# A change to a kernel

A Trainium2 kernel in raw Bass. Each change is traced through the code before it is run; then its result is given, and at the end why.

## The inputs

From the reference program:

~~~python
kernel_name = 'mk_gnn_ffn_d2_gnn_r16_4bb171'
~~~

The reference program's inputs, by name, type and shape:

~~~text
x: float32 [6250, 256]
src: int32 [100000]
dst: int32 [100000]
edge_attr_4: float32 [100000, 4]
edge_weight: float32 [100000]
L0_gnn_W1: float32 [256, 512]
L0_gnn_b1: float32 [512]
L0_gnn_W2: float32 [512, 256]
L0_gnn_b2: float32 [256]
L0_ffn_router_w: float32 [8, 256]
L0_ffn_w1: float32 [8, 256, 256]
L0_ffn_b1: float32 [8, 256]
L0_ffn_w2: float32 [8, 256, 256]
L0_ffn_b2: float32 [8, 256]
L1_gnn_mlp_w: float32 [5, 512, 256]
L1_gnn_mlp_b: float32 [5, 256]
L1_gnn_ew1: float32 [5, 1, 128]
L1_gnn_ew2: float32 [5, 3, 128]
L1_gnn_bn_g: float32 [5, 256]
L1_gnn_bn_b: float32 [5, 256]
L1_ffn_W_gat: float32 [256, 16]
L1_ffn_att_src: float32 [4, 4]
L1_ffn_att_dst: float32 [4, 4]
L1_ffn_b_gat: float32 [16]
L1_ffn_ln_gamma: float32 [16]
L1_ffn_ln_beta: float32 [16]
L1_ffn_W1: float32 [4, 256, 512]
L1_ffn_b1: float32 [4, 512]
L1_ffn_W2: float32 [4, 512, 256]
L1_ffn_b2: float32 [4, 256]
L1_ffn_edge_index: int32 [2, 65536]
~~~

## The kernel

This version passes the check below. Parts that the changes do not touch are left out, as marked.

~~~python
from contextlib import ExitStack
import concourse.bass as bass
from concourse import mybir
F32 = mybir.dt.float32
I32 = mybir.dt.int32
BF16 = mybir.dt.bfloat16
F16 = mybir.dt.float16
F32R = mybir.dt.float32r
ALU = mybir.AluOpType
ACT = mybir.ActivationFunctionType
AX = mybir.AxisListType
ds = bass.ds
P = 128
N, D = 6250, 256
NT = -(-N // P)
NP = NT * P
FB = D // P
# ... lines 18 to 24 left out
GT = 7
NG = NT // GT
GW = GT * P
# ... lines 28 to 35 left out
HX = HEADS * XD
XB = 8
LN_EPS = 1e-5
BN_EPS = 1e-5
BIG = 1e30
START = 1
# ... lines 42 to 53 left out
RA, RC, RD = 3, 6, 2
HW_N, HG = 20, 2
# ... lines 56 to 63 left out
NQ = LQ + HQ
# ... lines 65 to 79 left out
    return sum(pairs_in(n) for n in range(l))
def chunks_before(l):
    return sum(chunks_in(n) for n in range(l))
class Chain:
    def __init__(self, eng, sem, base=0):
        self.eng, self.sem, self.n = eng, sem, base
    def __call__(self, ins, wait=True):
        self.n = self.n + 1
        ins.then_inc(self.sem, 1)
        if wait:
            self.eng.wait_ge(self.sem, START + self.n)
def hold(eng):
    eng.nop(nofuse=True)
class Shared:
    pass
class Space:
    def __init__(self, nc, ctx, sems, name):
        self.nc, self.ctx, self.sems, self.name = nc, ctx, sems, name
    def sb(self, name, shape, dt=F32):
        return self.ctx.enter_context(self.nc.sbuf_tensor(f"{self.name}_{name}", shape, dt))[:]
    def ps(self, name, shape):
        return self.ctx.enter_context(self.nc.psum_tensor(f"{self.name}_{name}", shape, F32))[:]
    def sem(self, name, dma=False, pool_dma=False):
        handle = self.nc.alloc_semaphore(f"{self.name}_{name}")
        if not pool_dma:
            self.sems.append(handle)
        if not (dma or pool_dma):
            self.nc.sync.sem_inc(handle, START)
        return handle
class Sort:
    def __init__(self, sp, sh, T, nchunks, key, rec, row, cw, one, cuts=(), keys=NT, win=None):
        parts, self.one, self.keys = P, one, keys
        self.sh, self.parts, self.T, self.nchunks = sh, parts, T, nchunks
# ... lines 113 to 118 left out
        self.by = self.win
# ... lines 120 to 125 left out
        self.after = sp.sb("after", [lanes, nchunks])
# ... lines 127 to 133 left out
        self.link, self.summed, self.turned = sp.sem("link"), sp.sem("summed"), sp.sem("turned")
# ... lines 135 to 137 left out
        sh, parts = self.sh, self.parts
        link = Chain(dve, self.link)
# ... lines 140 to 147 left out
        before, keys = link.n, self.keys
# ... lines 149 to 158 left out
        link = Chain(dve, self.link, before + keys)
# ... lines 160 to 176 left out
        sh = self.sh
# ... lines 178 to 187 left out
        sh, parts, n_t, before = self.sh, self.parts, t1 - t0, link.n
# ... lines 189 to 215 left out
        link = Chain(dve, self.link, before + keys * per)
# ... lines 217 to 228 left out
        sh, parts = self.sh, self.parts
# ... lines 230 to 234 left out
        sh = self.sh
# ... lines 236 to 248 left out
        self.by, self.srcs = sp.sb("by", [P, T]), srcs
# ... lines 250 to 264 left out
        self.total, self.before = sp.sb("total", [P, 1]), self.sums[:, self.spare + 8:self.spare + 9]
# ... lines 266 to 272 left out
        sh, row = self.sh, slice(PAIR_ROW, PAIR_ROW + 1)
# ... lines 274 to 311 left out
        sh, keys, row = self.sh, self.keys, slice(PAIR_ROW, PAIR_ROW + 1)
        ends = self.ends[:, 1:keys + 1]
        last, cut, begin = (self.marks[:, n, :] for n in range(3))
# ... lines 315 to 377 left out
        nc.tensor.matmul(self.before, self.sh.below, self.total, start=True, stop=True).then_inc(self.ranked, 1)
        super().pe(nc, pe)
    def _tables_pe(self, nc, pe):
        sh = self.sh
# ... lines 382 to 401 left out
    def __init__(self, sp, T, row, rec, table, last_lanes=P):
        self.T, self.row, self.rec, self.table, self.last_lanes = T, row, rec, table, last_lanes
        self.written = [sp.sem(f"written{h}", pool_dma=True) for h in range(RINGS)]
# ... lines 405 to 430 left out
    def __init__(self, sp, nchunks, nodes, table, width, place=True):
        self.table, self.width = table, width
        self.turns = nchunks // SU
        self.nodes = nodes
        self.rows = [sp.sb(f"rows{s}", [P, U, width]) for s in range(S)] if place else None
        self.here = [sp.sem(f"here{s}", pool_dma=True) for s in range(S)]
        self.used = sp.sem("used")
# ... lines 438 to 448 left out
    def __init__(self, sp, sh, g, edges, cw, agg, agge=None, place=True, by=None):
        self.by = by
        self.sh, self.g, self.edges, self.cw, self.agg, self.agge = sh, g, edges, cw, agg, agge
        self.hot = [sp.sb(f"hot{s}", [P, U, P]) for s in range(S)] if place else None
        self.turns = g.turns
        self.hot_ready = sp.sem("hot_ready")
        self.bank = [sp.ps(f"bank{u}", [P, 512]) for u in range(U)]
        self.added = [sp.sem(f"added{u}") for u in range(U)]
        if agge is not None:
            self.edge_added = sp.sem("edge_added")
    def dve(self, nc, dve, it0, edge_terms, more_turns=0, more=None):
        turns = self.turns
        def turn(i, last):
            for s in range(S):
                if s + 1 < S:
                    self._matrices(nc, dve, it0 + i, i, s + 1, edge_terms)
                elif not last:
                    self._matrices(nc, dve, it0 + i + 1, i + 1, 0, edge_terms)
                self._sums(nc, dve, it0 + i, i, s, edge_terms)
# ... lines 468 to 520 left out
        self.flat, self.listed = flat, listed
# ... lines 522 to 526 left out
        self.raw = sp.sb("raw", [P, SU, RC])
        self.raw_here = [sp.sem(f"raw_here{s}", dma=True) for s in range(S)]
        self.landed, self.copied, self.attr_made = sp.sem("landed"), sp.sem("copied"), sp.sem("attr_made")
# ... lines 530 to 532 left out
    def dve(self, nc, dve, l, edge_terms, after_set):
        turns = self.turns_in(l)
        self._matrices(nc, dve, l, 0, 0, edge_terms)
        for i in range(turns):
            for s in range(S):
                if s + 1 < S:
                    self._matrices(nc, dve, l, i, s + 1, edge_terms)
                elif i + 1 < turns:
                    self._matrices(nc, dve, l, i + 1, 0, edge_terms)
                self._sums(nc, dve, pairs_before(l) // SU + i, i, s, edge_terms)
                after_set(i, s)
# ... lines 544 to 561 left out
        it = pairs_before(l) // SU + i
# ... lines 563 to 631 left out
        self.sh, self.table = sh, table
# ... lines 633 to 642 left out
        self.stored = [sp.sem(f"stored{j}", dma=True) for j in range(2)]
# ... lines 644 to 695 left out
    def sp(self, nc, sp):
        for w in range(HK):
            at = w // NT * GCODES
            sp.wait_ge(self.taken, START + w + 1)
            hold(sp)
            sp.dma_start(self.table[w % NT, :, at:at + GCODES], self.kept[w % 2]).then_inc(self.stored[w % 2], 16)
        for j in range(2):
            sp.wait_ge(self.stored[j], len(range(j, HK, 2)) * 16)
class Dense:
    SPAN = 2
    GROUPS = -(-NT // SPAN)
    UNITS = GROUPS * FB
    QUARTERS, SLOTS, RING = 4, 3, 4
    PER = HW_N // QUARTERS
    LOADS = GROUPS * QUARTERS
    OWN_LAST = (NP // HW - 1) * 5 // 4
    LOAD, SPLIT, BLOCKS, FIRST, LAG = OWN_LAST + 3, OWN_LAST + 8, OWN_LAST + 14, OWN_LAST + 16, 2
    SETS = LP // U - FIRST
# ... lines 714 to 717 left out
        self.sh, self.table, self.blocks, self.bank = sh, table, blocks, banks
# ... lines 719 to 723 left out
        self.slot = [flat[:, self.TABLE + j * self.SLOT:self.TABLE + (j + 1) * self.SLOT].bitcast(F16).rearrange(
            "p (w c) -> p w c", w=self.SPAN) for j in range(self.SLOTS)]
# ... lines 726 to 729 left out
        self.here = [sp.sem(f"dense_here{j}", dma=True) for j in range(self.SLOTS)]
# ... lines 731 to 810 left out
        groups = [g for g in range(self.GROUPS) if k == min(self.ended(g) + self.LAG, self.SETS - 1)]
# ... lines 812 to 824 left out
def group_rows(table, g):
    return table[ds(g * GW, GW), :].rearrange("(t p) d -> p t d", p=P)
class Grow:
# ... lines 828 to 830 left out
        self.sh, self.tok, self.x0, self.both, self.x2 = sh, sh.agg, x0, both, x2
        self.first, self.router, self.mixture = first, router, mixture
        self.w1, self.w2 = sp.sb("w1", [P, XB, FB, self.HB2 * P]), sp.sb("w2", [P, XB * self.HB2, D])
        self.b1, self.b2 = sp.sb("b1", [P, XB * self.HB2]), sp.sb("b2", [P, XB, D])
        weights = sp.sb("weights", [P, FB * self.HB1 * P + self.HB1 * D])
# ... lines 836 to 842 left out
        self.xn = spare(P, GT, D)
        self.c1, self.c2 = spare(P, self.HB1), spare(P, D)
        self.head = spare(P, FB, XB)
        self.logits, self.share = spare(P, NT, XB), spare(P, NT, XB)
        self.stats, self.mv = [spare(P, GT, 6) for _ in range(2)], [spare(P, GT, 2) for _ in range(2)]
        self.rstd = [spare(P, GT) for _ in range(2)]
        self.pre = [sp.ps(f"pre{j}", [P, 512])[:, 0:HW] for j in range(self.PRES)]
        banks = [sp.ps(f"y{j}", [P, 512]) for j in range(self.SLOTS2)]
        self.y, self.prod = [bank[:, 0:D] for bank in banks], banks[self.SLOTS2 - 1]
        self.turn = sp.ps("turn", [P, 512])[:, 0:D]
        self.first_here, self.head_here = sp.sem("first_here", dma=True), sp.sem("head_here", dma=True)
# ... lines 854 to 863 left out
        self.both_done, self.head_done, self.logit_kept = sp.sem("both_done"), sp.sem("head_done"), sp.sem("logit_kept")
        self.stated, self.aggred = sp.sem("stated"), sp.sem("aggred")
        self.var_done, self.root_done, self.inverted = sp.sem("var_done"), sp.sem("root_done"), sp.sem("inverted")
        self.xn_done, self.turned, self.kept = sp.sem("xn_done"), sp.sem("turned"), sp.sem("kept")
        self.link = sp.sem("link")
# ... lines 869 to 872 left out
        w1, b1, w2, b2 = self.first
# ... lines 874 to 883 left out
        w1, b1, w2, b2 = self.mixture
# ... lines 885 to 899 left out
        def load(g):
            sp.dma_start(self.acc2[g % 3], group_rows(self.both, g)).then_inc(self.base_here[g % 3], 16)
# ... lines 902 to 915 left out
        sh = self.sh
# ... lines 917 to 935 left out
        def turn(n):
            pe.wait_ge(self.xn_done, START + n + 1)
            if n:
                pe.wait_ge(self.kept, START + n)
            for f in range(FB):
                ins = nc.tensor.transpose(self.turn[:, f * P:(f + 1) * P], self.xn[:, n % GT, f * P:(f + 1) * P],
                                          sh.ident)
            ins.then_inc(self.turned, 1)
        def head(n):
            g, t = divmod(n, GT)
            pe.wait_ge(self.kept, START + n + 1)
            if t == 0 and g:
                pe.wait_ge(self.logit_kept, START + g)
            for f in range(FB):
                ins = nc.tensor.matmul(self.prod[:, t * 64:t * 64 + XB], self.tok[:, f, n * P:(n + 1) * P],
                                       self.head[:, f, :], start=(f == 0), stop=(f == FB - 1))
            ins.then_inc(self.head_done, 1)
# ... lines 953 to 1020 left out
        done, n = (self.y1, int(work / self.COST1)) if work < first else (self.y2, int((work - first) / self.COST2))
# ... lines 1022 to 1037 left out
        def keep(n):
            act.wait_ge(self.turned, START + n + 1)
            at = n % NT * P
            nc.scalar.copy(self.tok[:, :, at:at + P],
                           self.turn.rearrange("p (f n) -> p f n", f=FB)).then_inc(self.kept, 1)
# ... lines 1043 to 1092 left out
        stats, mv, rstd = self.stats[k % 2], self.mv[k % 2], self.rstd[k % 2]
# ... lines 1094 to 1102 left out
    def _normalise(self, nc, dve, k, x):
        mv, rstd = self.mv[k % 2], self.rstd[k % 2]
# ... lines 1105 to 1178 left out
class LastFfn:
    def __init__(self, sp, sh, tok, HB, w1, b1, w2, b2, share, base, out, parts, take):
        self.tok, self.HB, self.d, self.share, self.base, self.out = tok, HB, (w1, b1, w2, b2), share, base, out
# ... lines 1182 to 1184 left out
        self.w1, self.w2 = sp.sb("w1", [P, FB, HB * P]), sp.sb("w2", [P, HB, D])
        self.b1, self.b2 = sp.sb("b1", [P, HB]), sp.sb("b2", [P, D])
# ... lines 1187 to 1190 left out
        self.here, self.stored = ([sp.sem(f"{n}{j}", dma=True) for j in range(2)] for n in ("here", "stored"))
        self.pre_done, self.act_done, self.y_done = sp.sem("pre_done"), sp.sem("act_done"), sp.sem("y_done")
        self.y_used, self.part_added, self.link = sp.sem("y_used"), sp.sem("part_added"), sp.sem("link")
    def sp_load(self, nc, sp):
        w1, b1, w2, b2 = self.d
# ... lines 1196 to 1199 left out
    def sp(self, nc, sp):
        rows = self.out.shape[0] - (NG - 1) * GW
        whole, rest = rows // P, rows % P
        def load(g):
            j = g % 2
            if g > 1:
                sp.wait_ge(self.stored[j], g // 2 * 16)
            sp.dma_start(self.acc[j], group_rows(self.base, g)).then_inc(self.here[j], 16)
            for old, (table, _) in zip(self.old, self.parts):
                sp.dma_start(old[j], group_rows(table, g)).then_inc(self.here[j], 16)
# ... lines 1210 to 1218 left out
        sp.dma_start(self.out[at:at + whole * P, :].rearrange("(t p) d -> p t d", p=P),
                     self.acc[j][:, 0:whole, :]).then_inc(self.stored[j], 16)
        if rest:
            sp.dma_start(self.out[at + whole * P:at + rows, :],
                         self.acc[j][0:rest, whole, :]).then_inc(self.stored[j], 16)
        for k in range(2):
            sp.wait_ge(self.stored[k], (len(range(k, NG, 2)) + (1 if rest and k == j else 0)) * 16)
    def pe(self, nc, pe):
        HB = self.HB
# ... lines 1228 to 1254 left out
    def act(self, nc, act):
        act.wait_ge(self.loaded, 4 * 16)
        for g in range(NG):
            if g > 1:
                act.wait_ge(self.y_done, START + (g - 1) * GT)
            for b in range(self.HB):
                n = g * self.HB + b
                act.wait_ge(self.pre_done, START + n + 1)
                nc.scalar.activation(self.hid[g % 2][:, b, :].rearrange("p (m n) -> p m n", m=2),
                                     self.pre[n % 2][:, :, 0:HW], ACT.Gelu,
                                     bias=self.b1[:, b:b + 1]).then_inc(self.act_done, 1)
    def dve(self, nc, dve):
        terms = len(self.parts) + 1
        dve.wait_ge(self.loaded, 4 * 16)
        for g in range(NG):
            acc = self.acc[g % 2]
            dve.wait_ge(self.here[g % 2], (g // 2 + 1) * 16 * terms)
            for n in range(terms):
                for s in range(GT):
# ... lines 1274 to 1278 left out
                    else:
                        of, weight = self.b2, self.share[:, t, :]
                    nc.vector.scalar_tensor_tensor(a, of, weight, a, ALU.mult, ALU.add).then_inc(self.part_added, 1)
            for s in range(GT):
                a, t = acc[:, s, :], g * GT + s
                dve.wait_ge(self.part_added, START + ((g + 1) * terms - 1) * GT + s + 1)
                dve.wait_ge(self.y_done, START + t + 1)
# ... lines 1286 to 1369 stand in the diff
            hold(dve)
            for t in range(GT):
# ... lines 1372 to 1449 stand in the diff
    def __init__(self, sp, sh, win, rec, out):
        self.sh, self.win, self.rec, self.place, self.out = sh, win, rec, rec[:, :, 1], out
        bf = mybir.dt.bfloat16
        self.in_win = [sp.sb(f"in_win{j}", [P, self.COLS, NT], bf) for j in range(2)]
        self.in_place = [sp.sb(f"in_place{j}", [P, self.COLS, P], bf) for j in range(2)]
        self.away_win, self.away = sp.sb("away_win", [P, self.COLS, NT], bf), sp.sb("away", [P, self.COLS, P], bf)
        self.low, self.dinv = sp.sb("low", [NT, P]), sp.sb("dinv", [NT, P])
        bank = sp.ps("bank", [P, 512])
        self.deg, self.col = bank[0:NT, 0:P], bank[:, P:P + NT]
        self.squared, self.made, self.counted = sp.sem("squared"), sp.sem("made"), sp.sem("counted")
        self.floored, self.some_done, self.root_done = sp.sem("floored"), sp.sem("some_done"), sp.sem("root_done")
        self.inverted = sp.sem("inverted")
        self.dinv_done, self.turned = sp.sem("dinv_done"), sp.sem("turned")
        self.stored = sp.sem("stored", dma=True)
    def columns(self, i):
        return min(self.COLS, E1T - i * self.COLS)
    def dve_end(self, nc, dve):
        sh = self.sh
# ... lines 1468 to 1471 left out
        dve.wait_ge(self.root_done, START + 1)
        nc.vector.reciprocal(self.dinv, self.dinv).then_inc(self.inverted, 1)
# ... lines 1474 to 1476 left out
        dve.wait_ge(self.turned, START + 1)
# ... lines 1478 to 1485 left out
    def pe_end(self, nc, pe):
        pe.wait_ge(self.dinv_done, START + 1)
        nc.tensor.transpose(self.col, self.dinv, self.sh.ident[0:NT, 0:NT]).then_inc(self.turned, 1)
# ... lines 1489 to 1498 left out
        for to, away in ((self.in_win[j], self.away_win), (self.in_place[j], self.away)):
            ins = nc.scalar.activation(to[:, 0:n, :], away[:, 0:n, :], ACT.Relu, bias=self.sh.ones[:, 0:1], scale=-1.0)
        ins.then_inc(self.made, 1)
    def act(self, nc, act):
        for i in range(self.STEPS):
            self.act_step(nc, act, i)
        act.wait_ge(self.some_done, START + 1)
        nc.scalar.activation(self.dinv, self.dinv, ACT.Sqrt).then_inc(self.root_done, 1)
    def sp(self, nc, sp):
        sp.wait_ge(self.dinv_done, START + 1)
        sp.dma_start(self.out, self.dinv).then_inc(self.stored, 16)
        sp.wait_ge(self.stored, 16)
class LayerWeights:
    def __init__(self, sp, mlp_w, mlp_b, ew1, ew2, bn_g, bn_b):
        self.d = mlp_w, mlp_b, ew1, ew2, bn_g, bn_b
        self.w = sp.sb("w", [P, 2 * FB, D])
        self.ewt, self.b = sp.sb("ewt", [P, LAYERS, FB, 4]), sp.sb("b", [P, LAYERS * FB])
        self.bn_g, self.bn_b = (sp.sb(n, [P, LAYERS * FB]) for n in ("bn_g", "bn_b"))
        self.loaded, self.ew_clear = sp.sem("loaded", dma=True), sp.sem("ew_clear")
        self.w_here = sp.sem("w_here", dma=True)
# ... lines 1519 to 1521 left out
    def dve(self, nc, dve):
        nc.vector.memset(self.ewt, 0.0).then_inc(self.ew_clear, 1)
    def sp(self, nc, sp):
        mlp_w, mlp_b, ew1, ew2, bn_g, bn_b = self.d
        self.mix(sp, 0)
        for to, src in ((self.b, mlp_b), (self.bn_g, bn_g), (self.bn_b, bn_b)):
            sp.dma_start(to, src.rearrange("l (f p) -> p (l f)", p=P),
                         allow_slow_non_contiguous=True).then_inc(self.loaded, 16)
        sp.wait_ge(self.ew_clear, START + 1)
        hold(sp)
        sp.dma_start(self.ewt[:, :, 0, 3], ew1.rearrange("l k p -> p (l k)"),
                     allow_slow_non_contiguous=True).then_inc(self.loaded, 16)
        for l in range(LAYERS):
            sp.dma_start(self.ewt[:, l, 1, 0:3], ew2[l].rearrange("k p -> p k"),
                         allow_slow_non_contiguous=True).then_inc(self.loaded, 16)
class Layers:
# ... lines 1538 to 1542 left out
    def __init__(self, sp, sh, scat, edges, pairs, table, blocks, given):
        self.sh, self.scat, self.given, self.table = sh, scat, given, table
# ... lines 1545 to 1555 left out
        self.stats, self.mv = sp.sb("stats", [P, FB, self.TILES, 6]), sp.sb("mv", [P, FB, 2])
# ... lines 1557 to 1595 left out
    def act(self, nc, act):
# ... lines 1597 to 1606 left out
        def normalise(l):
            act.wait_ge(self.bn_ready, START + l)
            for m in range(self.TILES):
                for f in range(FB):
                    here = sh.h[:, f, m * HW:(m + 1) * HW]
                    ins = nc.scalar.activation(here, here, ACT.Relu, bias=sh.shift[:, f:f + 1],
                                               scale=sh.scale[:, f:f + 1])
# ... lines 1614 to 1805 left out
class Shares:
    def __init__(self, sp, v, E, all_first, share, tiles=None):
        self.v, self.E, self.all_first, self.share = v, E, all_first, share
        if tiles is None:
            tiles = [sp.sb(n, [P, NT, E]) for n in ("rank", "cmp", "ex")] + [sp.sb(n, [P, NT]) for n in ("most", "total")]
        self.rank, self.cmp, self.ex, self.most, self.total = tiles
        self.low_done, self.ex_done = sp.sem("gate_low"), sp.sem("gate_ex")
    def dve(self, nc, dve, link):
        E = self.E
# ... lines 1815 to 1828 left out
    def act(self, nc, act):
        act.wait_ge(self.low_done, START + 1)
        nc.scalar.activation(self.ex, self.ex, ACT.Exp).then_inc(self.ex_done, 1)
class Tail:
    EARLY, ALL = 2, 3
    HB = 4
    SETS = NC2 // U
# ... lines 1836 to 1990 left out
        def turn(g, last):
            for j in range(self.PER):
                if not (last and j + 1 == self.PER):
                    arrived(g, j + 1)
                experts(g, self.pieces(j))
                if not last or j + 2 < self.PER:
                    lift(g, j + 2)
# ... lines 1998 to 2300 left out
    def __init__(self, sp, sh, table):
        self.sh, self.table = sh, table
        self.x = [sp.sb(f"x{j}", [P, D]) for j in range(2)]
        self.turn = sp.ps("turn", [P, 512])[:, 0:D]
        self.here = [sp.sem(f"here{j}", dma=True) for j in range(2)]
        self.turned, self.added = sp.sem("turned"), sp.sem("added")
    def sp(self, nc, sp):
        def load(t, j, n):
            sp.wait_ge(self.turned, START + t - 1) if n is None else sp.wait_ge(self.turned, START)
            hold(sp)
            sp.dma_start(self.x[j], self.table[ds(t * P, P), :]).then_inc(self.here[j], 16)
# ... lines 2312 to 2326 left out
    def dve(self, nc, dve, t):
        dve.wait_ge(self.turned, START + t + 1)
        hold(dve)
        to = self.sh.agg[:, :, ds(t * P, P)]
        nc.vector.tensor_tensor(to, to, self.turn.rearrange("p (f n) -> p f n", f=FB), ALU.add).then_inc(self.added, 1)
class Spread:
# ... lines 2333 to 2389 left out
    def dve(self, nc, dve):
# ... lines 2391 to 2406 left out
        group = self.group
# ... lines 2408 to 2420 left out
def program(nc, x, src, dst, edge_attr_4, edge_weight, L0_gnn_W1, L0_gnn_b1, L0_gnn_W2, L0_gnn_b2, L0_ffn_router_w,
            L0_ffn_w1, L0_ffn_b1, L0_ffn_w2, L0_ffn_b2, L1_gnn_mlp_w, L1_gnn_mlp_b, L1_gnn_ew1, L1_gnn_ew2,
            L1_gnn_bn_g, L1_gnn_bn_b, L1_ffn_W_gat, L1_ffn_att_src, L1_ffn_att_dst, L1_ffn_b_gat, L1_ffn_ln_gamma,
            L1_ffn_ln_beta, L1_ffn_W1, L1_ffn_b1, L1_ffn_W2, L1_ffn_b2, L1_ffn_edge_index, out, last_phase=99):
    table = lambda name, shape: nc.dram_tensor(name, shape, F32, kind="Internal").ap()
    x0, xn0, both1, x2, x3 = (table(n, [NP, D]) for n in ("x0", "xn0", "both1", "x2", "x3"))
# ... lines 2427 to 2430 left out
    blocks = nc.dram_tensor("blocks", [NT, P, HCODES], F16, kind="Internal").ap()
    parts_y = [table(f"part_y{e}", [NP, D]) for e in range(Tail.ALL)]
    lanes = lambda lst: lst.rearrange("(p c) w -> p (c w)", p=P)
    with ExitStack() as whole:
# ... lines 2435 to 2484 left out
        def setup(space):
# ... lines 2486 to 2492 left out
            stored, listA_here = sp_.sem("stored", dma=True), sp_.sem("listA_here", dma=True)
            const, padded, recs, ready = (sp_.sem(n) for n in ("const", "padded", "recs", "ready"))
            ended = sp_.sem("ended")
            def load(sp, to, of, done):
                whole, rest = of[0:E1W * P], of[E1W * P:E1]
                if len(of.shape) == 1:
                    sp.dma_start(to[:, 0:E1W], whole.rearrange("(p t) -> p t", p=P)).then_inc(done, 16)
                    sp.dma_start(to[0:E1R, E1W:E1T], rest.rearrange("(p t) -> p t", t=1)).then_inc(done, 16)
                else:
                    sp.dma_start(to[:, 0:E1W, :], whole.rearrange("(p t) w -> p t w", p=P)).then_inc(done, 16)
                    sp.dma_start(to[0:E1R, E1W, :], rest).then_inc(done, 16)
            with nc.Block() as block:
                @block.sync
                def _(sp):
# ... lines 2507 to 2518 left out
                    sp.dma_start(x0[0:N, :], x).then_inc(stored, 16)
                    sp.wait_ge(padded, START + 4)
                    hold(sp)
                    sp.dma_start(x0[N:NP, :], zero).then_inc(stored, 16)
                    for pad, lst in zip(pads[1:], (listC, listD)):
                        sp.dma_start(lanes(lst), pad.rearrange("p c w -> p (c w)")).then_inc(stored, 16)
                    sp.wait_ge(stored, 4 * 16)
                    sp.wait_ge(recs, START + 2)
                @block.gpsimd
                def _(pool):
# ... lines 2529 to 2540 left out
                    nc.gpsimd.memset(sh.ident, 0.0).then_inc(const, 1)
# ... lines 2542 to 2565 left out
                def _(act):
                    act.wait_ge(loaded, 8 * 16)
                    act.wait_ge(ready, START + 1)
                    nc.scalar.copy(recA.bitcast(I32)[:, :, 0], dst_sb)
                    nc.scalar.copy(recA[:, :, 2], wt_sb).then_inc(recs, 1)
                    nc.scalar.copy(recC.bitcast(I32)[:, :, 0], src_sb)
                    nc.scalar.copy(recC[:, :, 2:6], attr_sb)
                    nc.scalar.copy(recD.bitcast(I32)[:, :, 0], from_sb).then_inc(recs, 1)
# ... lines 2574 to 2577 left out
                    dve.wait_ge(src_here, 2 * 16)
                    dve.wait_ge(ready, START + 1)
                    sort.dve(nc, dve)
                @block.tensor
                def _(pe):
# ... lines 2583 to 2589 stand in the diff
                one = bank[:, 0:1]
                sortC = PackedSort(space("sortC"), sh, E1T, dst_sb, recC, rowC, one, rows, src_sb, winC)
                sortD = Sort(space("sortD"), sh, E2T, NC2, to_sb, recD, rowD, cwD, one)
                with nc.Block() as block:
                    @block.sync
                    def _(sp):
                        norm.sp(nc, sp)
                    @block.scalar
                    def _(act):
                        norm.act(nc, act)
# ... lines 2600 to 2604 left out
                    def _(dve):
                        nc.vector.memset(one, 1.0).then_inc(numbers_made, 1)
                        norm.dve(nc, dve)
# ... lines 2608 to 2614 left out
        def first_sums(space):
# ... lines 2616 to 2621 left out
            here, zeroed = sp_.sem("here", dma=True), sp_.sem("zeroed")
            with nc.Block() as block:
# ... lines 2624 to 2639 left out
                def _(dve):
# ... lines 2641 to 2644 left out
                    def add_own(t):
                        dve.wait_ge(a.added[U - 1], START + (t + 1) * S)
                        add.dve(nc, dve, t)
                        dve.wait_ge(add.added, START + t + 1)
# ... lines 2649 to 2651 left out
                def _(pe):
                    nc.tensor.sem_inc(g.used, AHEAD)
                    def turn(i):
                        for s in range(S):
                            a.pe_set(nc, pe, i, s)
# ... lines 2657 to 2669 left out
        def dense(space, ffn, pool_part=None, ones=None):
            with nc.Block() as block:
# ... lines 2672 to 2682 left out
                def _(dve):
                    if ones is not None:
                        tile, done = ones
# ... lines 2686 to 2693 left out
        def grow_rows(space):
# ... lines 2695 to 2698 left out
            listed = cut(sh.h)(P, NQ, RC)
# ... lines 2700 to 2719 left out
        def messages(space):
# ... lines 2721 to 2727 left out
            with ExitStack() as part:
                space2 = lambda n: Space(nc, part, sp_.sems, "msg_" + n)
                take = cut(sh.agg)
                listed = take(P, NQ, RC)
# ... lines 2732 to 2796 left out
        def last_mixture(space):
            sp_ = space("gat")
            share = sp_.sb("share", [P, NT, XD])
            with ExitStack() as part:
                space2 = lambda n: Space(nc, part, sp_.sems, "gat_" + n)
                q = space2("in")
                h16, edges = q.sb("h16", [P, NT, HX]), q.sb("edges", [P, NC2, RD])
# ... lines 2804 to 2825 stand in the diff
                                         lanes(listD)).then_inc(edges_here, 16)
                            sp.wait_ge(edges_here, 16)
                        @block.gpsimd
                        def _(pool):
                            scatD.pool(nc, pool, GROW_D + SPREAD_D + BUILD_D + FIRST_D + sum(PER_D), E2T)
                            scatD.pool_done(pool)
                            nc.gpsimd.sem_inc(listed, 1)
                        @block.scalar
                        def _(act):
# ... lines 2835 to 2841 stand in the diff
                            norm.dve(nc, dve)
                tail = Tail(space2("att"), sh, h16, nodesD, edges, cwD, share,
                            [L1_ffn_att_src.rearrange("h x -> (h x)"), L1_ffn_att_dst.rearrange("h x -> (h x)"),
                             L1_ffn_b_gat, L1_ffn_ln_gamma, L1_ffn_ln_beta], (w1, w2, b1, b2), parts_y,
# ... lines 2846 to 2862 left out
            ffn = LastFfn(space("ffn"), sh, sh.h, 4, L1_ffn_W1[Tail.ALL], L1_ffn_b1[Tail.ALL], L1_ffn_W2[Tail.ALL],
                          L1_ffn_b2[Tail.ALL], share[:, :, Tail.ALL:XD], x3, out,
                          [(parts_y[e], share[:, :, e:e + 1]) for e in range(Tail.ALL)], cut(sh.agg))
# ... lines 2866 to 2875 left out
def kernel(**inputs):
# ... lines 2877 to 2882 left out
    for name in _INS:
        a = _np.ascontiguousarray(inputs[name])
        arrays[f"in_{name}_dram"] = a
        args.append(nc.dram_tensor(f"in_{name}_dram", a.shape, _mybir.dt.from_np(a.dtype), kind="ExternalInput").ap())
# ... lines 2887 to 2890 left out
~~~

## The check

Each version is built for the chip and then run in the instruction-level simulator with its race detector on. The run must end, and the outputs must be finite and agree with the reference within bounds. A version can fail by a data race, a semaphore race, a deadlock, NaN or inf, wrong values, a read of memory that it has not written, or a refusal by the build. The simulator fills memory that was never written with NaN and refuses most reads of bytes that still belong to an earlier tile.

## Change 1, to the kernel above

~~~diff
--- before.py
+++ after.py
@@ -1286,84 +1286,116 @@
                 nc.vector.scalar_tensor_tensor(a, self.y[t % 4][:, 0:D], self.share[:, t, :], a, ALU.mult,
                                                ALU.add).then_inc(self.y_used, 1)
 class Norm:
-    def __init__(self, sp, sh, src, normed=None, both=None, tok=None, head=None, head_out=None, add=None,
-                 summed=None, depth=2):
-        self.sh, self.src, self.normed, self.both, self.tok = sh, src, normed, both, tok
-        self.head, self.head_out, self.add, self.summed = head, head_out, add, summed
-        self.depth = depth
-        self.x, self.xn = [sp.sb(f"x{j}", [P, GT, D]) for j in range(depth)], sp.sb("xn", [P, GT, D])
-        self.sum = sp.sb("sum", [P, GT, D]) if both is not None else None
+    def __init__(self, sp, src, normed):
+        self.src, self.normed = src, normed
+        self.x, self.xn = sp.sb("x", [P, GT, D]), sp.sb("xn", [P, GT, D])
         self.stats, self.mv, self.rstd = sp.sb("stats", [P, GT, 6]), sp.sb("mv", [P, GT, 2]), sp.sb("rstd", [P, GT])
-        if tok is not None:
-            self.turn = [sp.ps(f"turn{j}", [P, 512]) for j in range(4)]
-        self.here = [sp.sem(f"here{j}", dma=True) for j in range(depth)]
-        self.link, self.stored = sp.sem("link"), sp.sem("stored")
-        self.var_done, self.root_done = sp.sem("var_done"), sp.sem("root_done")
-        self.turned, self.xn_done, self.out_done = sp.sem("turned"), sp.sem("xn_done"), sp.sem("out_done")
-        self.stores = (normed is not None) + (both is not None) + (summed is not None)
-        if tok is not None:
-            self.slot = sp.sb("slot", [P, GT, D])
-            self.copied = [sp.sem(f"copied{j}") for j in range(2)]
-            self.slotted = sp.sem("slotted")
-        if head is not None:
-            self.M = head_out.shape[2]
-            self.prod = sp.ps("prod", [P, 512])
-            self.head_done, self.head_used = sp.sem("head_done"), sp.sem("head_used")
-        if add is not None:
-            self.raw = sp.sb("raw", [P, FB, GW])
-            self.applied = sp.sem("applied")
-            self.added = [sp.sem(f"added{j}") for j in range(2)]
-            self.add_turned = sp.sem("add_turned")
-    def groups(self, eng, group):
-        for i in range(0, NG // 2):
-            for j in range(2):
-                group(i * 2 + j, j, i, False)
-        group(NG - 1, 0, NG // 2, True)
+        self.here, self.stored = sp.sem("here", dma=True), sp.sem("stored")
+        self.link, self.var_done, self.root_done = sp.sem("link"), sp.sem("var_done"), sp.sem("root_done")
+        self.xn_done = sp.sem("xn_done")
     def sp(self, nc, sp):
-        def load(g, j):
-            sp.dma_start(self.x[j % self.depth], group_rows(self.src, g)).then_inc(self.here[j % self.depth], 16)
-        def load_next(g, j):
-            done = g + (2 - self.depth)
-            sp.wait_ge(self.stored, START + done * (16 * self.stores))
+        for g in range(NG):
+            if g:
+                sp.wait_ge(self.xn_done, START + g * GT)
+                hold(sp)
+            sp.dma_start(self.x, group_rows(self.src, g)).then_inc(self.here, 16)
+            sp.wait_ge(self.xn_done, START + (g + 1) * GT)
             hold(sp)
-            sp.wait_ge(self.out_done, START + done)
-            hold(sp)
-            load(g + 1, j + 1)
-        def store(g, j):
-            if self.summed is not None:
-                sp.wait_ge(self.added[0], START + (g + 1) * 4)
-                hold(sp)
-                sp.wait_ge(self.added[1], START + (g + 1) * 3)
-                hold(sp)
-                sp.dma_start(group_rows(self.summed, g), self.x[j % self.depth]).then_inc(self.stored, 16)
-            sp.wait_ge(self.out_done, START + g + 1)
-            hold(sp)
-            if self.normed is not None:
-                sp.dma_start(group_rows(self.normed, g), self.xn).then_inc(self.stored, 16)
-            if self.both is not None:
-                sp.dma_start(group_rows(self.both, g), self.sum).then_inc(self.stored, 16)
-        def group(g, j, i, last):
-            if self.depth == 2 and not last:
-                load_next(g, j)
-            store(g, j)
-            if self.depth == 1 and not last:
-                load_next(g, j)
-        load(0, 0)
-        self.groups(sp, group)
-        sp.wait_ge(self.stored, START + NG * 16 * self.stores)
+            sp.dma_start(group_rows(self.normed, g), self.xn).then_inc(self.stored, 16)
+        sp.wait_ge(self.stored, START + NG * 16)
     PER = 3
     def dve(self, nc, dve):
-        def group(g, j, i, last):
-            x = self.x[j % self.depth]
+        for g in range(NG):
             link = Chain(dve, self.link, g * self.PER)
-            dve.wait_ge(self.here[j % self.depth], (i if self.depth == 2 else g) * 16 + 16)
-            if self.add is not None:
-                for t in range(GT):
-                    dve.wait_ge(self.add_turned, START + g * GT + t + 1)
-                    nc.vector.tensor_tensor(x[:, t, :], x[:, t, :], self.turn[t % 2][:, 0:D],
-                                            ALU.add).then_inc(self.added[t % 2], 1)
-                dve.wait_ge(self.added[0], START + (g + 1) * 4)
-                dve.wait_ge(self.added[1], START + (g + 1) * 3)
+            dve.wait_ge(self.here, (g + 1) * 16)
+            for t in range(GT):
+                ins = nc.vector.bn_stats(self.stats[:, t, :], self.x[:, t, :])
+            link(ins)
+            hold(dve)
+            for t in range(GT):
+                ins = nc.vector.bn_aggr(self.mv[:, t, :], self.stats[:, t, :])
+            link(ins)
+            nc.vector.tensor_scalar(self.rstd, self.mv[:, :, 1], LN_EPS, None, ALU.add).then_inc(self.var_done, 1)
+            dve.wait_ge(self.root_done, START + g + 1)
+            link(nc.vector.reciprocal(self.rstd, self.rstd))
+            dve.wait_ge(self.stored, START + g * 16)
+            for t in range(GT):
+                nc.vector.tensor_scalar(self.xn[:, t, :], self.x[:, t, :], self.mv[:, t, 0:1], self.rstd[:, t:t + 1],
+                                        ALU.subtract, ALU.mult).then_inc(self.xn_done, 1)
+    def act(self, nc, act):
+        for g in range(NG):
+            act.wait_ge(self.var_done, START + g + 1)
+            nc.scalar.activation(self.rstd, self.rstd, ACT.Sqrt).then_inc(self.root_done, 1)
+class LastNorm:
+    DEPTH = 3
+    def __init__(self, sp, sh, src, tok, head, head_out, summed, weights):
+        self.sh, self.src, self.tok, self.head, self.head_out = sh, src, tok, head, head_out
+        self.summed, self.weights = summed, weights
+        self.x, self.xn = [sp.sb(f"x{j}", [P, GT, D]) for j in range(self.DEPTH)], sp.sb("xn", [P, GT, D])
+        self.raw = sp.sb("raw", [P, FB, GW])
+        self.stats, self.mv, self.rstd = sp.sb("stats", [P, GT, 6]), sp.sb("mv", [P, GT, 2]), sp.sb("rstd", [P, GT])
+        self.turn = [sp.ps(f"turn{j}", [P, 512]) for j in range(4)]
+        self.prod, self.M = sp.ps("prod", [P, 512]), head_out.shape[2]
+        self.here = [sp.sem(f"here{j}", dma=True) for j in range(self.DEPTH)]
+        self.head_here, self.weights_here = sp.sem("head_here", dma=True), sp.sem("weights_here", dma=True)
+        self.link = sp.sem("link")
+        self.stored = [sp.sem(f"stored{j}", dma=True) for j in range(self.DEPTH)]
+        self.var_done, self.root_done = sp.sem("var_done"), sp.sem("root_done")
+        self.turned, self.xn_done = sp.sem("turned"), sp.sem("xn_done")
+        self.copied = [sp.sem(f"copied{j}") for j in range(2)]
+        self.head_done, self.head_used = sp.sem("head_done"), sp.sem("head_used")
+        self.applied, self.add_turned = sp.sem("applied"), sp.sem("add_turned")
+        self.added = [sp.sem(f"added{j}") for j in range(2)]
+    def summed_up(self, eng, g):
+        eng.wait_ge(self.added[0], START + (g + 1) * 4)
+        hold(eng)
+        eng.wait_ge(self.added[1], START + (g + 1) * 3)
+        hold(eng)
+    def sp(self, nc, sp, head_from):
+        def load(g):
+            j = g % self.DEPTH
+            sp.dma_start(self.x[j], group_rows(self.src, g)).then_inc(self.here[j], 16)
+        def store(g):
+            self.summed_up(sp, g)
+            sp.dma_start(group_rows(self.summed, g), self.x[g % self.DEPTH]).then_inc(self.stored[g % self.DEPTH], 16)
+        load(0)
+        sp.dma_start(self.head, head_from).then_inc(self.head_here, 16)
+        for g in range(1, self.DEPTH):
+            load(g)
+        store(0)
+        for g in range(NG):
+            for to, src in self.weights[g:g + 1] if g + 1 < NG else self.weights[g:]:
+                sp.dma_start(to, src, allow_slow_non_contiguous=True).then_inc(self.weights_here, 16)
+            if g + 1 < NG:
+                store(g + 1)
+            if g + self.DEPTH < NG:
+                sp.wait_ge(self.xn_done, START + (g + 1) * GT)
+                hold(sp)
+                sp.wait_ge(self.stored[g % self.DEPTH], (g // self.DEPTH + 1) * 16)
+                hold(sp)
+                load(g + self.DEPTH)
+        for j in range(self.DEPTH):
+            sp.wait_ge(self.stored[j], len(range(j, NG, self.DEPTH)) * 16)
+        sp.wait_ge(self.weights_here, len(self.weights) * 16)
+    PER = 3
+    def dve(self, nc, dve):
+        def add(g):
+            x = self.x[g % self.DEPTH]
+            dve.wait_ge(self.here[g % self.DEPTH], (g // self.DEPTH + 1) * 16)
+            for t in range(GT):
+                dve.wait_ge(self.add_turned, START + g * GT + t + 1)
+                nc.vector.tensor_tensor(x[:, t, :], x[:, t, :], self.turn[t % 2][:, 0:D],
+                                        ALU.add).then_inc(self.added[t % 2], 1)
+        def keep_head(g):
+            dve.wait_ge(self.head_done, START + (g + 1) * GT)
+            nc.vector.tensor_copy(self.head_out[:, ds(g * GT, GT), :],
+                                  self.prod[:, 0:GT * 64].rearrange("p (t m) -> p t m", t=GT)[:, :, 0:self.M]
+                                  ).then_inc(self.head_used, 1)
+        add(0)
+        for g in range(NG):
+            x = self.x[g % self.DEPTH]
+            link = Chain(dve, self.link, g * self.PER)
+            self.summed_up(dve, g)
             for t in range(GT):
                 ins = nc.vector.bn_stats(self.stats[:, t, :], x[:, t, :])
             link(ins)
@@ -1372,78 +1404,78 @@
                 ins = nc.vector.bn_aggr(self.mv[:, t, :], self.stats[:, t, :])
             link(ins)
             nc.vector.tensor_scalar(self.rstd, self.mv[:, :, 1], LN_EPS, None, ALU.add).then_inc(self.var_done, 1)
+            if g + 1 < NG:
+                add(g + 1)
+            if g:
+                keep_head(g - 1)
             dve.wait_ge(self.root_done, START + g + 1)
             link(nc.vector.reciprocal(self.rstd, self.rstd))
-            if self.normed is not None or self.both is not None:
-                dve.wait_ge(self.stored, START + g * (16 * self.stores))
-            if self.tok is not None:
-                dve.wait_ge(self.turned, START + g * GT)
+            dve.wait_ge(self.turned, START + g * GT)
             for t in range(GT):
-                ins = nc.vector.tensor_scalar(self.xn[:, t, :], x[:, t, :], self.mv[:, t, 0:1],
-                                              self.rstd[:, t:t + 1], ALU.subtract, ALU.mult)
-                ins.then_inc(self.xn_done, 1)
-            dve.wait_ge(self.xn_done, START + (g + 1) * GT)
-            if self.both is not None:
-                nc.vector.tensor_tensor(self.sum, x, self.xn, ALU.add).then_inc(self.out_done, 1)
-            else:
-                nc.vector.sem_inc(self.out_done, 1)
-            if self.head is not None:
-                dve.wait_ge(self.head_done, START + (g + 1) * GT)
-                nc.vector.tensor_copy(self.head_out[:, ds(g * GT, GT), :],
-                                      self.prod[:, 0:GT * 64].rearrange("p (t m) -> p t m", t=GT)[:, :, 0:self.M]
-                                      ).then_inc(self.head_used, 1)
-        self.groups(dve, group)
+                nc.vector.tensor_scalar(self.xn[:, t, :], x[:, t, :], self.mv[:, t, 0:1], self.rstd[:, t:t + 1],
+                                        ALU.subtract, ALU.mult).then_inc(self.xn_done, 1)
+        keep_head(NG - 1)
     def pe(self, nc, pe):
-        if self.add is None and self.tok is None:
-            return
-        for g in range(0, NG):
-            if self.add is not None:
-                pe.wait_ge(self.applied, START + g + 1)
-                for t in range(GT):
-                    j = t % 2
-                    pe.wait_ge(self.added[j], START + g * (4 - j) + t // 2)
-                    for f in range(FB):
-                        ins = nc.tensor.transpose(self.turn[j][:, f * P:(f + 1) * P],
-                                                  self.raw[:, f, t * P:(t + 1) * P], self.sh.ident)
-                    ins.then_inc(self.add_turned, 1)
-            def head(t):
-                pe.wait_ge(self.slotted, START + g * GT + t + 1)
-                if t == 0:
-                    pe.wait_ge(self.head_used, START + g)
-                for f in range(FB):
-                    ins = nc.tensor.matmul(self.prod[:, t * 64:t * 64 + self.M], self.slot[:, t, f * P:(f + 1) * P],
-                                           self.head[:, f, :], start=(f == 0), stop=(f == FB - 1))
-                ins.then_inc(self.head_done, 1)
+        def add(g):
+            pe.wait_ge(self.applied, START + g + 1)
             for t in range(GT):
                 j = t % 2
-                pe.wait_ge(self.xn_done, START + g * GT + t + 1)
-                pe.wait_ge(self.copied[j], START + g * (4 - j) + t // 2)
+                pe.wait_ge(self.added[j], START + g * (4 - j) + t // 2)
                 for f in range(FB):
-                    ins = nc.tensor.transpose(self.turn[2 + j][:, f * P:(f + 1) * P],
-                                              self.xn[:, t, f * P:(f + 1) * P], self.sh.ident)
-                ins.then_inc(self.turned, 1)
-                if self.head is not None and t:
-                    head(t - 1)
-            if self.head is not None:
-                head(GT - 1)
+                    ins = nc.tensor.transpose(self.turn[j][:, f * P:(f + 1) * P],
+                                              self.raw[:, f, t * P:(t + 1) * P], self.sh.ident)
+                ins.then_inc(self.add_turned, 1)
+        def turn(g, t):
+            j = t % 2
+            pe.wait_ge(self.xn_done, START + g * GT + t + 1)
+            pe.wait_ge(self.copied[j], START + g * (4 - j) + t // 2)
+            for f in range(FB):
+                ins = nc.tensor.transpose(self.turn[2 + j][:, f * P:(f + 1) * P],
+                                          self.xn[:, t, f * P:(f + 1) * P], self.sh.ident)
+            ins.then_inc(self.turned, 1)
+        def head(g, t):
+            if t == 0:
+                pe.wait_ge(self.head_used, START + g)
+            pe.wait_ge(self.copied[t % 2], START + g * (4 - t % 2) + t // 2 + 1)
+            for f in range(FB):
+                ins = nc.tensor.matmul(self.prod[:, t * 64:t * 64 + self.M],
+                                       self.tok[:, f, (g * GT + t) * P:(g * GT + t + 1) * P], self.head[:, f, :],
+                                       start=(f == 0), stop=(f == FB - 1))
+            ins.then_inc(self.head_done, 1)
+        add(0)
+        pe.wait_ge(self.head_here, 16)
+        for g in range(NG):
+            if g + 1 < NG:
+                add(g + 1)
+            for t in range(GT):
+                turn(g, t)
+                if t:
+                    head(g, t - 1)
+            head(g, GT - 1)
     def act(self, nc, act):
-        for g in range(0, NG):
-            if self.add is not None:
+        def apply(g, f):
+            if f == 0:
                 act.wait_ge(self.add_turned, START + g * GT)
-                for f in range(FB):
-                    ins = nc.scalar.activation(self.raw[:, f, :], self.add[:, f, ds(g * GW, GW)], ACT.Identity,
-                                               bias=self.sh.shift[:, f:f + 1], scale=self.sh.scale[:, f:f + 1])
+            ins = nc.scalar.activation(self.raw[:, f, :], self.tok[:, f, ds(g * GW, GW)], ACT.Identity,
+                                       bias=self.sh.shift[:, f:f + 1], scale=self.sh.scale[:, f:f + 1])
+            if f == FB - 1:
                 ins.then_inc(self.applied, 1)
+        def keep(g, t):
+            j = t % 2
+            act.wait_ge(self.turned, START + g * GT + t + 1)
+            nc.scalar.copy(self.tok[:, :, ds((g * GT + t) * P, P)],
+                           self.turn[2 + j][:, 0:D].rearrange("p (f n) -> p f n", f=FB)).then_inc(self.copied[j], 1)
+        for f in range(FB):
+            apply(0, f)
+        for f in range(FB):
+            apply(1, f)
+        for g in range(NG):
             act.wait_ge(self.var_done, START + g + 1)
             nc.scalar.activation(self.rstd, self.rstd, ACT.Sqrt).then_inc(self.root_done, 1)
-            for t in range(GT if self.tok is not None else 0):
-                j = t % 2
-                act.wait_ge(self.turned, START + g * GT + t + 1)
-                if self.head is not None:
-                    act.wait_ge(self.head_done, START + g * GT)
-                    nc.scalar.copy(self.slot[:, t, :], self.turn[2 + j][:, 0:D]).then_inc(self.slotted, 1)
-                nc.scalar.copy(self.tok[:, :, ds((g * GT + t) * P, P)],
-                               self.turn[2 + j][:, 0:D].rearrange("p (f n) -> p f n", f=FB)).then_inc(self.copied[j], 1)
+            for t in range(GT):
+                if g + 2 < NG and t in (0, 3):
+                    apply(g + 2, t // 3)
+                keep(g, t)
 class Degree:
     COLS = 16
     STEPS = -(-E1T // COLS)
@@ -2583,7 +2615,7 @@
                     pe.wait_ge(ready, START + 1)
                     sort.pe(nc, pe)
         def place_first(space):
-            norm = Norm(space("norm"), sh, x0, normed=xn0, depth=1)
+            norm = Norm(space("norm"), x0, xn0)
             with ExitStack() as psum:
                 numbers = space("numbers")
                 bank, numbers_made = numbers.ps("bank", [P, 512]), numbers.sem("made")
@@ -2804,22 +2836,20 @@
                 w1 = [q.sb(f"w1_{e}", [P, FB, Tail.HB * P]) for e in range(Tail.ALL)]
                 w2 = [q.sb(f"w2_{e}", [P, Tail.HB, D]) for e in range(Tail.ALL)]
                 b1, b2 = q.sb("b1", [P, Tail.ALL * Tail.HB]), q.sb("b2", [3, Tail.ALL, D])
-                here, edges_here, listed = q.sem("here", dma=True), q.sem("edges_here", dma=True), q.sem("listed")
+                edges_here, listed = q.sem("edges_here", dma=True), q.sem("listed")
                 with ExitStack() as part1:
                     space3 = lambda n: Space(nc, part1, sp_.sems, "gat_" + n)
                     head = space3("head").sb("w", [P, FB, HX])
-                    norm = Norm(space3("norm"), sh, x2, tok=sh.h, head=head, head_out=h16, add=sh.h, summed=x3)
+                    weights = [(b1, L1_ffn_b1[0:Tail.ALL].rearrange("e (b p) -> p (e b)", p=P)),
+                               (b2, L1_ffn_b2[0:Tail.ALL].partition_broadcast(3))]
+                    for e in range(Tail.ALL):
+                        weights.append((w1[e], L1_ffn_W1[e].rearrange("(f p) h -> p f h", p=P)))
+                        weights.append((w2[e], L1_ffn_W2[e].rearrange("(b p) d -> p b d", p=P)))
+                    norm = LastNorm(space3("norm"), sh, x2, sh.h, head, h16, x3, weights)
                     with nc.Block() as block:
                         @block.sync
                         def _(sp):
-                            sp.dma_start(head, L1_ffn_W_gat.rearrange("(f p) m -> p f m", p=P)).then_inc(here, 16)
-                            sp.dma_start(b1, L1_ffn_b1[0:Tail.ALL].rearrange("e (b p) -> p (e b)", p=P),
-                                         allow_slow_non_contiguous=True).then_inc(here, 16)
-                            sp.dma_start(b2, L1_ffn_b2[0:Tail.ALL].partition_broadcast(3)).then_inc(here, 16)
-                            for e in range(Tail.ALL):
-                                sp.dma_start(w1[e], L1_ffn_W1[e].rearrange("(f p) h -> p f h", p=P)).then_inc(here, 16)
-                                sp.dma_start(w2[e], L1_ffn_W2[e].rearrange("(b p) d -> p b d", p=P)).then_inc(here, 16)
-                            norm.sp(nc, sp)
+                            norm.sp(nc, sp, L1_ffn_W_gat.rearrange("(f p) m -> p f m", p=P))
                             sp.wait_ge(listed, START + 1)
                             hold(sp)
                             sp.dma_start(edges.rearrange("p c w -> p (c w)"),
@@ -2835,7 +2865,6 @@
                             norm.act(nc, act)
                         @block.tensor
                         def _(pe):
-                            pe.wait_ge(here, (3 + 2 * Tail.ALL) * 16)
                             norm.pe(nc, pe)
                         @block.vector
                         def _(dve):
~~~

### Trace

1. Hunks in order.
- Hunk 1 splits `Norm`. The small `Norm` has one `x`, one `xn`, `here`, `stored`, `link`, `var_done`, `root_done` and `xn_done`.
- The new `LastNorm` has three `x` slots, `xn`, `raw`, `turn[0..3]`, `prod`, and per-slot `here` and `stored`. `slot`, `slotted` and `out_done` go.
- Hunk 2 reorders DVE, PE and ACT in `LastNorm`: `add(g+1)` runs ahead, `keep_head` lags by one group, and the head matmul reads `tok`.
- Hunk 3 is `Norm(space("norm"), x0, xn0)`.
- Hunk 4 builds `weights`, constructs `LastNorm` and moves the weight DMAs into `norm.sp`.
- Hunk 5 drops the PE wait on `here`.

2. Constants. N=6250 gives NT=49, and GT=7 gives NG=7. Even t are 0, 2, 4, 6, so `added[0]` and `copied[0]` gain 4 a group. Odd t give 3. This matches `4 - j`.

3. Small `Norm`, x. Load g waits `xn_done >= START + g*GT`, so every read of x for group g-1 is finished. Only one load is in flight, so `here >= (g+1)*16` cannot be met by a different load. Could `xn` be overwritten during its store? DVE waits `stored >= START + g*16` first, and store g+1 is issued only after `xn_done` of g+1, so the two stores never overlap. The final wait is START+112, with 7 stores of 16.

4. Small `Norm`, removed wait. The old DVE waited `xn_done` at the end of each group. Group g+1 now writes `stats`, `mv` and `rstd` after `wait_ge(self.here, (g+2)*16)`. That load was issued after SP saw `xn_done` START+(g+1)*7, so the last reads of `mv` and `rstd` are ordered. `link` is called three times and PER=3, so the bases 0, 3, 6 agree.

5. `LastNorm` slots. Load g+3 writes `x[g % 3]`. Its readers are the in-place add, `bn_stats` and the normalise of g, covered by `xn_done` START+(g+1)*7, and the summed store, covered by `stored[g%3] >= (g//3+1)*16`. For g=0 the store was issued before the loop. For g=3 it went out in iteration 2, and the wait is 32 on `stored[0]`. Loads are 0,1,2 and then 3..6 for g=0..3. Final counts are 3, 2, 2 stores. One DMA is in flight per slot semaphore, so partial increments from separate DMAs cannot mix there.

6. SP progress. `store(g+1)` in iteration g waits for `add(g+1)` on DVE. DVE runs that before it needs `root_done`, and it needs load g+1. For g=2 that is load 3, issued in iteration 0. No circle includes SP.

7. First trips of the compute engines. ACT runs `apply(0)`, making `applied` START+1. PE `add(0)` and DVE `add(0)` alternate over `turn[0/1]`. ACT `apply(1)` waits `add_turned` START+7, then sets `applied` START+2. PE sees `head_here` and runs `add(1)`; t=0 needs `added[0]` START+4, given by DVE `add(0)`, and t=2 needs START+5. DVE, after statistics of 0 and `var_done`, supplies these in `add(1)`. ACT does the root, then `apply(2,0)` waits `add_turned` START+14, which PE and DVE reach without anything further from ACT. DVE then takes `root_done` and writes `xn`. PE turns, ACT keeps, PE heads. At t=3 ACT completes `apply(2)`.

8. Middle trip, g=3. PE `add(4)` needs `applied` START+5; ACT gave it in its trip g=2 at t=3. DVE trip 3 does `add(4)`, then `keep_head(2)` on `head_done` START+21, which PE finished before `add(4)`. ACT trip 3 performs the root, then `apply(5,0)` waits `add_turned` START+35, the total of add 0..4. PE `head(3,0)` waits `head_used` START+3, given by `keep_head(2)`, which stands before the normalise. All are reachable.

9. Last trips. `apply(g+2)` stops at g=4 with group 6, and PE and DVE `add(g+1)` stop at g=5. At g=6 DVE runs `keep_head(5)`, normalises, then `keep_head(6)` waits START+49, exactly the 49 heads. No deadlock appears.

10. `raw` has one buffer. `apply(g+2,0)` waits for all transposes of add g+1. Part f=1 at t=3 has no wait of its own, but follows in ACT's strict FIFO queue, and no PE read of `raw` intervenes because `add(g+2)` waits `applied`. The final f carries the increment.

11. `tok` is both input and output. `keep(g,t)` writes group g; `apply(g)` read it two groups earlier. `keep` waits `turned`, which depends on DVE work, which depends on PE having taken `applied`. Simultaneous `apply(g+2)` reads other columns. The head's `tok` block is written by `keep`; PE waits `copied[t%2] >= START + g*(4-t%2) + t//2 + 1`. For g=1, t=6 that is START+8, the eighth even copy.

12. PSUM. The `turn[2+j]` rewrite waits for the earlier copy; t=2 of g=1 needs `copied[0]` START+5, correct. `turn[0/1]` are read by DVE only after `add_turned`. In `prod` each t runs start and stop in sequence, so clearing the bank's written bits, as the Trainium skill's PSUM page describes, breaks no open accumulation. `keep_head` never meets a PE write to `prod`.

13. DVE hazards after the lost `xn_done` wait in `LastNorm`. `bn_aggr` of g+1 writes `mv`, read by the normalise of g. Between them is the linked `bn_stats`. The Trainium skill's PSUM page calls the VectorE queue strict FIFO, and the wait is on an increment from an instruction after the reads. `rstd` follows a second link. New x sums are read only after `summed_up`. `xn` is rewritten after `turned` START+g*7. Root and reciprocal are each waited on.

14. Weights. The list has 2+6=8 entries; g=0..5 issue one each, g=6 issues entries 6 and 7. The wait is 8*16. Inside the block only PE's head uses a weight, covered by `head_here`; the other tiles belong to `q` and are not read by `LastNorm`.

15. Space. Old: x 14336, xn 7168, slot 7168, raw 7168 = 35840 bytes a partition. New: x 21504, xn 7168, raw 7168 = 35840. PSUM stays at five banks. Semaphores rise by two in this phase; the total in use is not printed.

16. Names. The small `Norm` has no `pe`. The PE body in `place_first` is left out, so whether it called `norm.pe` is not visible; no printed line does. The head matmul's stationary slice is 128 contiguous columns of `sh.h`, a tile `LastFfn` also receives as tokens.

17. Weighing. No printed line yields a race, a circle or a wrong count. The riskiest new access is PE's read of `tok` while ACT rewrites that tile in place, closed by the `copied` wait in `head`. The remaining risk lies in unseen callers and the semaphore total. The forecast is a pass.

Verdict before the run: it passes the check (chance of passing: 86 in 100).

### Result

The version passed the check. It also gave the right result on a Trainium2 chip.

## Why change 1 passed

A near version failed with a semaphore race:

~~~text
SemaphoreRace: SP (I-199280) waits for semaphore $161 gat_norm_stored >= 16, which can be met by SP (I-199270) (incremented it to 16) and also by SP (I-199276) (incremented it to 32): on hardware the wait may pass after either.
~~~

From that version to this one:

~~~diff
--- before.py
+++ after.py
@@ -1339,5 +1339,6 @@
         self.here = [sp.sem(f"here{j}", dma=True) for j in range(self.DEPTH)]
         self.head_here, self.weights_here = sp.sem("head_here", dma=True), sp.sem("weights_here", dma=True)
-        self.link, self.stored = sp.sem("link"), sp.sem("stored", dma=True)
+        self.link = sp.sem("link")
+        self.stored = [sp.sem(f"stored{j}", dma=True) for j in range(self.DEPTH)]
         self.var_done, self.root_done = sp.sem("var_done"), sp.sem("root_done")
         self.turned, self.xn_done = sp.sem("turned"), sp.sem("xn_done")
@@ -1357,5 +1358,5 @@
         def store(g):
             self.summed_up(sp, g)
-            sp.dma_start(group_rows(self.summed, g), self.x[g % self.DEPTH]).then_inc(self.stored, 16)
+            sp.dma_start(group_rows(self.summed, g), self.x[g % self.DEPTH]).then_inc(self.stored[g % self.DEPTH], 16)
         load(0)
         sp.dma_start(self.head, head_from).then_inc(self.head_here, 16)
@@ -1371,8 +1372,9 @@
                 sp.wait_ge(self.xn_done, START + (g + 1) * GT)
                 hold(sp)
-                sp.wait_ge(self.stored, (g + 1) * 16)
+                sp.wait_ge(self.stored[g % self.DEPTH], (g // self.DEPTH + 1) * 16)
                 hold(sp)
                 load(g + self.DEPTH)
-        sp.wait_ge(self.stored, NG * 16)
+        for j in range(self.DEPTH):
+            sp.wait_ge(self.stored[j], len(range(j, NG, self.DEPTH)) * 16)
         sp.wait_ge(self.weights_here, len(self.weights) * 16)
     PER = 3
~~~

The easiest place to break was the recycling of an `x` slot while summed stores are still in flight. `store(g + 1)` is issued before SP waits for store g, so two stores can be outstanding.

In the near version both incremented one `stored`. The wait for 16 before `load(3)` could be met by either of two SP increments, as the message says: one took `gat_norm_stored` to 16, another to 32. These are `store(0)` and `store(1)`, the only DMAs on `stored` issued before that wait. The DMA skill page gives the hardware reason: engines finish independently, so increments of two DMAs sharing a semaphore can fill the count before the first has landed. The wait before `load(3)` then does not prove that `store(0)` has landed.

Here `.then_inc(self.stored[g % self.DEPTH], 16)` gives each slot its own semaphore, and the wait becomes `(g // self.DEPTH + 1) * 16`. The next user of `stored[0]` is `store(3)`, issued in trip 2, after trip 0 has waited for 16. Likewise `store(4)` follows the wait of trip 1, `store(5)` that of trip 2, and `store(6)` that of trip 3 for 32. The final totals are 48, 32 and 32, for three, two and two stores.

`xn_done` covers the normalise that reads the same slot.

The trace in hindsight. Step 5 decided it: it separated the stores by slot, checked the wait of 32 on `stored[0]` and counted 3, 2, 2 stores. It closed exactly the risk that the near version met, although step 17 ranked the in-place `tok` as riskier.

The recount agrees: 35840 bytes before and after, five PSUM banks, two more semaphores, eight weight DMAs, 49 heads.

Step 16 rested on the left-out PE body of `place_first`, and step 15 left the total of semaphores open. The pass settles both for this build: no missing `pe` is called and the semaphores fit. The correct run on a Trainium2 chip is separate evidence from the simulator's pass.

To carry over. When a change lets a second DMA be issued before the first is waited for, check that each in-flight buffer has its own semaphore, and that the next DMA on that semaphore is ordered after the wait for the previous one, or after the increments which that wait counts. DMAs may share a semaphore, as the eight on `weights_here` do, where the only wait is for the total of all of them.
